# A change to a kernel

A Trainium2 kernel in raw Bass. Each change is traced through the code before it is run; then its result is given, and at the end why.

## The inputs

From the reference program:

~~~python
kernel_name = 'mk_decoder_preln_d1_seqx_r8_d90bc3'
~~~

The reference program's inputs, by name, type and shape:

~~~text
x: float32 [64, 64, 128]
ctx_1024: float32 [64, 64, 128]
L0_attn_W_DQ: float32 [128, 32]
L0_attn_b_DQ: float32 [32]
L0_attn_W_UQ: float32 [32, 1024]
L0_attn_b_UQ: float32 [1024]
L0_attn_W_DKV: float32 [128, 32]
L0_attn_b_DKV: float32 [32]
L0_attn_W_UK: float32 [32, 1024]
L0_attn_b_UK: float32 [1024]
L0_attn_W_UV: float32 [32, 1024]
L0_attn_b_UV: float32 [1024]
L0_attn_W_QR: float32 [32, 256]
L0_attn_b_QR: float32 [256]
L0_attn_W_KR: float32 [128, 32]
L0_attn_b_KR: float32 [32]
L0_attn_W_O: float32 [1024, 128]
L0_attn_b_O: float32 [128]
L0_xattn_Wg: float32 [128, 8]
L0_xattn_bg: float32 [8]
L0_xattn_W1: float32 [8, 128, 512]
L0_xattn_b1: float32 [8, 512]
L0_xattn_W2: float32 [8, 512, 128]
L0_xattn_b2: float32 [8, 128]
L0_ffn_gate_w: float32 [32, 128]
L0_ffn_gate_bias: float32 [32]
L0_ffn_w_gate: float32 [32, 64, 128]
L0_ffn_w_up: float32 [32, 64, 128]
L0_ffn_w_down: float32 [32, 128, 64]
L0_ffn_sh_gate: float32 [128, 128]
L0_ffn_sh_up: float32 [128, 128]
L0_ffn_sh_down: float32 [128, 128]
~~~

## The kernel

This version passes the check below. Parts that the changes do not touch are left out, as marked.

~~~python
import math
from contextlib import ExitStack
import concourse.bass as bass
from concourse import mybir
F32 = mybir.dt.float32
F32R = mybir.dt.float32r
U32 = mybir.dt.uint32
I32 = mybir.dt.int32
ALU = mybir.AluOpType
ACT = mybir.ActivationFunctionType
AX = mybir.AxisListType
ds = bass.ds
P = 128
T, D = 4096, 128
NT = T // P
ST = 512
NS = T // ST
TPS = ST // P
S = 64
SPT = P // S
H, DK, DC, DR = 8, 128, 32, 32
QR = DC + 1
KV = DC + DR
HP = H // 2
KR = S + QR
E1, F1 = 8, 512
FB = F1 // P
NC1 = E1 * FB
NBK = (2 * T + E1 * (ST - 1)) // ST
NCB = NBK * FB
E2, I2 = 32, 64
NP2 = E2 // 2
NC2 = NP2 + 1
# ... lines 34 to 40 stand in the diff
            cq=((-5, 0),), kvS=((-4, 0),), cqS=((-3, 0),), kvlo=((-3, 0),),
            keys=((-3, 0), (-3, 1), (-2, 2), (-2, 3)), kst=((-2, 0), (-2, 1), (-1, 2), (-1, 3)), v=((0, 0),), vh=((1, 0),))
LAG = dict(exp=1, sum=2, norm=3, pT=4, u=5, out=6, rstd=7, xs=9, scatter=10)
LEAD = 12
TAIL = 11
def head_steps(n, names):
    return [(name, (n - offset) // TPS, part) for name in names for offset, part in HEAD[name]
            if (n - offset) % TPS == 0 and 0 <= (n - offset) // TPS < NS]
SM_SCALE = 1.0 / math.sqrt(DK + DR)
HUGE = 1e30
LAG1, NB1, RB1, WB, XB, BB = 4, 6, 4, 3, 3, 6
LAG2, RB2, CB2, TB2 = 3, 4, 3, 5
SC = 4
BG = 2
# ... lines 55 to 61 left out
    def __init__(self, eng, sem, per=0):
        self.eng, self.sem, self.per, self.base, self.k = eng, sem, per, 0, 0
    def round(self, j):
        self.base, self.k = j * self.per, 0
    def done(self, ins):
        self.k += 1
        ins.then_inc(self.sem, 1)
        self.eng.wait_ge(self.sem, self.base + self.k)
    def end(self):
        assert self.k == self.per, (self.k, self.per)
def decoder_kernel(nc, x, ctx_in, W_DQ, b_DQ, W_UQ, b_UQ, W_DKV, b_DKV, W_UK, b_UK, W_UV, b_UV, W_QR, b_QR,
# ... lines 73 to 76 left out
    def row(ap):
        return ap.rearrange("(o n) -> o n", o=1)
    def col(ap):
        return ap.rearrange("(n o) -> n o", o=1)
    x_v, out_v, ctx_v = tiles(x), tiles(out), tiles(ctx_in)
    xs = nc.dram_tensor("x_sorted", (NBK * ST, D), F32, kind="Internal").ap()
# ... lines 83 to 85 left out
    with ExitStack() as stack:
        def allocator(st):
            return lambda name, shape, dt=F32: st.enter_context(nc.sbuf_tensor(name, shape, dt))
        sb = allocator(stack)
        bank = [stack.enter_context(nc.psum_tensor(f"bank{i}", [P, 512], F32)) for i in range(4)]
        score_banks = stack.enter_context(nc.psum_tensor("score_banks", [P, 2, 512], F32))
# ... lines 92 to 100 stand in the diff
        ident = sb("ident", [P, P])
        before = sb("before", [P, GR, GR])
        mhalf = sb("mhalf", [P, NT])
        meps = sb("meps", [P, TPS])
        spare = sb("spare", [P, 1])
        one = sb("one", [P, 1])
        warm = sb("warm", [P, 1])
        mv1 = sb("mv1", [P, NT, 2])
        nm1 = sb("nm1", [P, NT])
        wts = sb("wts", [P, NT, 2])
        posi = sb("posi", [P, NT, 2], U32)
# ... lines 112 to 118 stand in the diff
            kb = sb("kb", [P, HP])
            Nov = sb("Nov", [P, 2, D])
            obz = sb("obz", [P, D])
            wdqh, wdql = (sb(n, [P, KR], F32R) for n in ("wdqh", "wdql"))
            wkvh, wkvl = (sb(n, [P, 2 * KV], F32R) for n in ("wkvh", "wkvl"))
            bq = sb("bq", [KR, 1])
            bkv = sb("bkv", [2 * KV, 1])
            vf = sb("vf", [P, 2, TPS * SPT, 2, DC])
            lgt, pick, pick2, pa, pb = (sb(n, [P, NT, E1]) for n in ("lgt", "pick", "pick2", "pa", "pb"))
# ... lines 128 to 134 left out
            nblk, nexc, ninc, nbase = (sb(n, [P, E1]) for n in ("nblk", "nexc", "ninc", "nbase"))
# ... lines 136 to 182 stand in the diff
            h1h, h1l = (a(n, [P, NB1, ST], F32R) for n in ("h1h", "h1l"))
            yT = a("yT", [P, 2, ST])
# ... lines 185 to 195 stand in the diff
            accS = a("accS", [P, ST])
# ... lines 197 to 209 left out
        def gate_bank1(n):
# ... lines 211 to 220 stand in the diff
        s_xg = [sem(f"sorted_in{i}") for i in range(XB)]
        s_y = [sem(f"sorted_out{i}") for i in range(2)]
        s_sc = [sem(f"scattered{i}") for i in range(SC)]
        s_yg = [[sem(f"gathered{i}_{h}") for h in range(2)] for i in range(2)]
        s_pchain, s_dchain = sem("pool_chain"), sem("dve_chain")
        s_stat, s_rstd1 = sem("ln1_stats"), sem("ln1_rstd")
        s_ctp, s_cxT, s_lg1, s_lgt = (
            sem(n) for n in ("ctx_transposed", "ctxT", "router1_logits", "router1_logits_read"))
        s_shift, s_exp1 = sem("router1_shifted"), sem("router1_exp")
        s_picked, s_rank, s_pos, s_eb = (
# ... lines 231 to 237 stand in the diff
            "u_ps uh o_ps x1 bst mva eps rstd xs").split()}
        B = {n: sem("f1_" + n) for n in (
            "xT_ps xh xl up r hh hl dn yT yt_ps ysb w1h w1l w2h w2l").split()}
        F = {n: sem("f2_" + n) for n in (
            "up gate act rc t dn accS tp x2 cmb1 cmb bst pstat prstd pnb pxn pxT_ps fxh xT fxl lg sc cw c_ps cT "
            "chain").split()}
# ... lines 244 to 250 stand in the diff
                c = g % 4 * 4
                return [(hi[:, c:c + 4, :], lo[:, c:c + 4, :] if lo is not None else None, slice(0, 4))]
# ... lines 253 to 301 stand in the diff
                if b >= WB:
                    sp.wait_ge(B["w1l"], b - WB + 1)
                    sp.wait_ge(B["w2l"], b - WB + 1)
                if b >= BB:
                    sp.wait_ge(B["yT"], b - BB + 1)
# ... lines 307 to 325 left out
            for b in range(NBK):
                if b + XB < NBK:
                    load_sorted(b + XB)
                if b + WB < NBK:
# ... lines 330 to 335 stand in the diff
                sp.wait_ge(F["x2"], i + 1)
                sp.dma_start(out_v[:, i * TPS:(i + 1) * TPS, :], x_all[:, i * TPS:(i + 1) * TPS, :]).then_inc(s_out, 16)
            def spread_c(j):
                sp.wait_ge(F["cT"], j + 1)
                sp.dma_start(cs[j], cT[:, :]).then_inc(s_cs, 16)
                sp.wait_ge(s_cs, 16 * (j + 1))
                rows = cs[j].rearrange("(k q) t -> q k t", q=2)
                for g in range(NBG):
                    at = slice(g * BG, (g + 1) * BG)
# ... lines 345 to 359 left out
            sp.wait_ge(s_out, 16 * NS)
        @block.gpsimd
        def _(pool):
            ch = Chain(pool, s_pchain)
# ... lines 364 to 380 stand in the diff
            pool.affine_select(out=before[:, :, :], in_=before[:, :, :], compare_op=ALU.is_gt, fill=0.0,
                               base=0, pattern=[[1, GR], [-1, GR]], channel_multiplier=0).then_inc(s_consts, 1)
            pool.iota(thr[:, :], pattern=[[ST, E1]], base=0, channel_multiplier=0,
                      allow_small_or_imprecise_dtypes=True).then_inc(s_consts, 1)
            pool.iota(blk[:, :], pattern=[[1, NBK]], base=0, channel_multiplier=0,
                      allow_small_or_imprecise_dtypes=True).then_inc(s_consts, 1)
            pool.memset(onesM[:, :], 1.0).then_inc(s_consts, 1)
            ch.done(pool.memset(tri[:, :], 1.0))
# ... lines 389 to 402 stand in the diff
                pool.tensor_tensor(at, at, rden[:, n % NP, :, :].to_broadcast([P, H, S]), ALU.mult)\
                    .then_inc(A["p"], 1)
            def rstd_pair(m):
                pool.wait_ge(A["mva"], m + 1)
                at = mva[:, (m - 1) % 8:(m - 1) % 8 + 2, 1]
# ... lines 408 to 484 left out
        def _(act):
# ... lines 486 to 535 stand in the diff
                    ins.then_inc(A["xn"], 1)
            def head(name, m, part):
                q = m % 2
                if name == "xn":
                    normalise1(m, part)
                if name == "xh":
                    act.wait_ge(A["xT"], m + 1)
                    if m >= 1:
                        act.wait_ge(A["cq_ps"], m)
                    copy(xnh[:, :], bank[1][:, :]).then_inc(A["xh"], 1)
                if name == "kvS":
                    act.wait_ge(A["kv_ps"], m + 1)
                    act.activation(kvS[:, q, :], bank[2][:, :], ACT.Identity, bias=bkv[:, :])
                    act.activation(ckvD[:, q, :, :, :], bank[2][0:DC, :].rearrange("p (b s) -> p b s", s=S).unsqueeze(2)
                                   .to_broadcast([DC, TPS * SPT, 2, S]), ACT.Identity, bias=bkv[0:DC, :])\
                        .then_inc(A["kvh"], 1)
                if name == "cqS":
                    act.wait_ge(A["cq_ps"], m + 1)
                    if m >= 2:
                        act.wait_ge(A["s_ps"], (m - 1) * TPS)
                    act.activation(cq[:, q, :], bank[3][0:KR, :], ACT.Identity, bias=bq[:, :]).then_inc(A["cq"], 1)
                if name == "kst":
                    act.wait_ge(A["k_ps"], m * HP + part + 1)
                    if m >= 2 and part == 0:
                        act.wait_ge(A["s_ps"], (m - 1) * TPS)
                    act.activation(kst[:, q, part, :], bank[2 + part % 2][0:KR, :], ACT.Identity,
                                   bias=kb[0:KR, part:part + 1]).then_inc(A["kst"], 1)
                if name == "vh":
                    act.wait_ge(A["v_ps"], m + 1)
                    if m >= 2:
                        act.wait_ge(A["u_ps"], (m - 1) * TPS)
                    vp = bank[1][:, 0:TPS * SPT * DC].rearrange("p (b c) -> p b c", c=DC)
                    for j in range(2):
                        at = slice(j * S, (j + 1) * S)
                        ins = copy(vf[at, q, :, j, :], vp[at, :, :])
                    ins.then_inc(A["vh"], 1)
            act.wait_ge(s_rstd1, 1)
            def exponent(n):
                act.wait_ge(A["sm"], n + 1)
                at = sm[:, n % NP, :]
                act.activation(at, at, ACT.Exp, scale=SM_SCALE).then_inc(A["exp"], 1)
            def transposed_p(n):
                act.wait_ge(A["pT_ps"], n + 1)
                if n >= 1:
                    act.wait_ge(A["u_ps"], n)
                copy(ph[:, :], bank[6][:, :]).then_inc(A["ph"], 1)
            def values(n):
                act.wait_ge(A["u_ps"], n + 1)
                if n >= 1:
                    act.wait_ge(A["o_ps"], n)
# ... lines 586 to 600 stand in the diff
                act.wait_ge(B["xT_ps"], b + 1)
                if b >= 2:
                    act.wait_ge(B["up"], FB * (b - 1))
                copy(xh[:, b % 2, :], bank[6][:, :]).then_inc(B["xh"], 1)
# ... lines 605 to 649 left out
            def prep_c(j):
# ... lines 651 to 653 left out
                copy(cT[:, :], bank[7][0:E2, :]).then_inc(F["cT"], 1)
            def acc_out(j):
                act.wait_ge(F["dn"], (j + 1) * NC2)
# ... lines 657 to 662 stand in the diff
            prep_sc(0)
# ... lines 664 to 684 left out
        def _(dve):
            tt, ts = dve.tensor_tensor, dve.tensor_scalar
            ch = Chain(dve, s_dchain)
            dve.memset(obz[:, :], 0.0)
            dve.memset(GB[KV:P, :, :, :].bitcast(F32), 0.0)
            dve.memset(wdq_f[:, DC:S], 0.0)
            dve.memset(wdq_f[:, S + DC:KR], 0.0)
# ... lines 692 to 728 stand in the diff
                ch.done(dve.tensor_reduce(top[:, :, :], values, AX.X, ALU.max))
# ... lines 730 to 788 left out
            def head(name, m, part):
                q = m % 2
                if name == "xl":
                    dve.wait_ge(A["xh"], m + 1)
                    tt(xnl[:, :], bank[1][:, :], xnh[:, :].bitcast(F32), ALU.subtract).then_inc(A["xl"], 1)
                if name == "kvlo":
                    dve.wait_ge(A["kvh"], m + 1)
                    at = kvS[KV:2 * KV, q, :]
                    dve.scalar_tensor_tensor(at, bank[2][KV:2 * KV, :], bkv[KV:2 * KV, :], at.bitcast(F32),
                                             ALU.add, ALU.subtract).then_inc(A["kv"], 1)
# ... lines 799 to 857 left out
            for n in range(NCB):
# ... lines 859 to 862 left out
                    sorted_low(b + 1)
# ... lines 864 to 869 stand in the diff
                for c in range(2):
# ... lines 871 to 951 left out
            for i in range(NS):
                for p in range(NC2):
# ... lines 954 to 966 left out
                    else:
# ... lines 968 to 973 left out
                        tt(t_s[:, n % TB2, :], rc_s[:, m % CB2, :], bcb[:, p - 1, :], ALU.mult).then_inc(F["t"], 1)
            residual(NS - 1)
        @block.tensor
        def _(pe):
            mm = pe.matmul
# ... lines 979 to 1011 stand in the diff
                mm(dst, wqr_a[:, h, :, :].rearrange("p r c -> p (r c)"), ident[0:QR, 0:S], start=False, stop=True)
            for h in range(H):
# ... lines 1014 to 1047 stand in the diff
                return mm(dst, wl, xh, start=False, stop=stop)
            def blocks(ap, b):
                return ap.rearrange("p (c b s) -> p c b s", b=SPT, s=S)[:, :, b, :]
            def head(name, m, part):
                q = m % 2
                if name == "xT":
                    pe.wait_ge(A["xn"], m + 1)
                    if m >= 2:
                        pe.wait_ge(A["vh"], m - 1)
                    for t in range(TPS):
                        ins = transpose(bank[1][:, t * P:(t + 1) * P], xn[:, q, t, :])
# ... lines 1059 to 1064 stand in the diff
                if name == "cq":
                    if m >= 1:
                        pe.wait_ge(A["kst"], m * HP)
                    three(bank[3][0:KR, :], wdqh[:, :], wdql[:, :], xnh[:, :], xnl[:, :]).then_inc(A["cq_ps"], 1)
# ... lines 1069 to 1074 stand in the diff
                        pe.wait_ge(A["kst"], m * HP + part - 1)
                    dst = bank[2 + part % 2][0:KR, :]
# ... lines 1077 to 1085 left out
                                        ckvD[:, q, b, :, :].rearrange("p j s -> p (j s)"))
                    ins.then_inc(A["v_ps"], 1)
# ... lines 1088 to 1095 stand in the diff
                    ins = mm(bank[0][:, 0:D], uS[:, c, :], Nov[:, c, :], start=False, stop=(c == 1))
                ins.then_inc(A["o_ps"], 1)
            def transposed_p(n):
                pe.wait_ge(A["p"], n + 1)
                if n >= 1:
                    pe.wait_ge(A["ph"], n)
                for c in range(H // 2):
                    ins = transpose(bank[6][:, c * P:(c + 1) * P], sm[:, n % NP, c * P:(c + 1) * P])
                ins.then_inc(A["pT_ps"], 1)
# ... lines 1105 to 1118 left out
            def score(n):
# ... lines 1120 to 1125 left out
                for b in range(SPT):
                    at = slice(t * P + b * S, t * P + (b + 1) * S)
                    for j in range(2):
                        rows = slice(j * S, j * S + QR)
                        ins = mm(score_banks[b * S:(b + 1) * S, j, 0:HP * S].rearrange("p (k t) -> p k t", k=HP),
                                 cq[rows, m % 2, at], kst[rows, m % 2, :, at], start=True, stop=True)
# ... lines 1132 to 1137 stand in the diff
                    mm(bank[0][:, NT * E1:2 * NT * E1], onesM[:, :], chosen, start=True, stop=True).then_inc(s_rank, 1)
# ... lines 1139 to 1184 left out
            for n in range(NCB + LAG1 + 3):
# ... lines 1186 to 1190 left out
                if 0 <= n - LAG1 < NCB:
# ... lines 1192 to 1197 stand in the diff
                n, w = i * NC2 + p, weights_of(p)
                at = slice((i % 2) * ST, (i % 2 + 1) * ST)
# ... lines 1200 to 1236 left out
            def prep_c(j):
# ... lines 1238 to 1241 left out
                    ins = transpose(bank[7][0:E2, t * P:(t + 1) * P], cw[:, t, :])
# ... lines 1243 to 1248 stand in the diff
                for p in range(NC2):
# ... lines 1250 to 1285 left out
~~~

## The check

Each version is built for the chip and then run in the instruction-level simulator with its race detector on. The run must end, and the outputs must be finite and agree with the reference within bounds. A version can fail by a data race, a semaphore race, a deadlock, NaN or inf, wrong values, a read of memory that it has not written, or a refusal by the build. The simulator fills memory that was never written with NaN and refuses most reads of bytes that still belong to an earlier tile.

## Change 1, to the kernel above

~~~diff
--- before.py
+++ after.py
@@ -34,7 +34,7 @@
 GR, GE, TOPG = 8, 4, 4
 NG = NC2 // 4 * 3 + 1
 NP = 6
-RAWS = 5
+FB2 = (0, 1, 4, 5)
 SCALE2 = 2.5
 EPS = 1e-5
 HEAD = dict(xn=((-12, 0), (-11, 1), (-9, 2), (-9, 3)), xT=((-7, 0),), xh=((-6, 0),), xl=((-5, 0),), kv=((-5, 0),),
@@ -92,9 +92,6 @@
         bank += [score_banks[:, i, :] for i in range(2)]
         bank += [stack.enter_context(nc.psum_tensor(f"bank{i}", [P, 512], F32)) for i in range(6, 8)]
         x_all = sb("x_all", [P, NT, D])
-        Gh, Gl = (sb(n, [P, NC2, P], F32R) for n in ("Gh", "Gl"))
-        Uh, Ul = (sb(n, [P, NC2, P], F32R) for n in ("Uh", "Ul"))
-        Dn = sb("Dn", [P, NC2, P])
         bT = sb("bT", [P, E1, FB + 1])
         gwT = sb("gwT", [P, E2])
         gbias = sb("gbias", [P, E2])
@@ -112,7 +109,6 @@
         ebi = sb("ebi", [P, NBK], I32)
         wraw = sb("wraw", [P, WB, 2, F1])
         bcur = sb("bcur", [P, BB, FB + 1])
-        W1h, W1l, W2h, W2l = (sb(n, [P, 2, F1], F32R) for n in ("W1h", "W1l", "W2h", "W2l"))
         with ExitStack() as outer:
             sb = allocator(outer)
             GA, GB = (sb(n, [P, HP, 2, S], F32R) for n in ("GA", "GB"))
@@ -136,47 +132,44 @@
             ebf = sb("ebf", [P, NBK])
             tri = sb("tri", [P, P])
             onesM = sb("onesM", [P, P])
-            with ExitStack() as st:
-                a = allocator(st)
-                raw = a("raw", [P, RAWS, 4, P])
-                rsh = a("rsh", [P, 3, P])
-                wq_a, wk_a, wv_a = (a(n, [QR, H, DK]) for n in ("wq_a", "wk_a", "wv_a"))
-                wqr_a = a("wqr_a", [QR, H, 2, KV])
-                wo_a = a("wo_a", [P, H, D])
-                hq = a("hq", [P, H, S])
-                hkD = a("hkD", [P, H, 2, KV])
-                hkb = a("hkb", [P, H, 1])
-                hv = a("hv", [P, H, QR])
-                wdq_f, wkv_f = a("wdq_f", [P, KR]), a("wkv_f", [P, 2 * KV])
-                b1f = a("b1f", [NC1, P])
-                gwf = a("gwf", [E2, D])
-                bo_row = a("bo_row", [1, D])
-                brow, gbrow = a("brow", [1, E1]), a("gbrow", [1, E2])
-                bgb = a("bgb", [P, E1])
-                ones_r = a("ones_r", [1, P])
-                wg_a = a("wg_a", [P, E1])
-                b2r = a("b2r", [E1, D])
-                cst = wraw[:, 0:2, 0, :].rearrange("p b (t d) -> p b t d", t=TPS)
-                cxT = (hq[:, :, :].rearrange("p h c -> p (h c)"),
-                       hkD[:, 0:4, :, :].rearrange("p h r c -> p (h r c)"))
-                st6 = pick[:, :, 0:6]
-            with ExitStack() as st:
-                a = allocator(st)
-                xn = a("xn", [P, 2, TPS, D])
-                xnh, xnl = (a(n, [P, ST], F32R) for n in ("xnh", "xnl"))
-                cq = a("cq", [KR, 2, ST])
-                kvS = a("kvS", [2 * KV, 2, ST], F32R)
-                ckvD = a("ckvD", [DC, 2, TPS * SPT, 2, S])
-                kst = a("kst", [KR, 2, HP, ST])
-                smax, ssum, rden = (a(n, [P, NP, H, 1]) for n in ("smax", "ssum", "rden"))
-                sm = a("sm", [P, NP, H * S])
-                ph = a("ph", [P, H * S])
-                uS = a("uS", [P, 2, P])
-                st6a = a("st6a", [P, 2, 6])
-                mva = a("mva", [P, 8, 2])
-                xsb = a("xsb", [P, SC, D])
+            a = sb
+            ctxb = a("ctxb", [P, NS, TPS, P])
+            cxT = a("cxT", [P, 2, ST])
+            wq_a, wk_a, wv_a = (a(n, [QR, H, DK]) for n in ("wq_a", "wk_a", "wv_a"))
+            wqr_a = a("wqr_a", [QR, H, 2, KV])
+            wo_a = a("wo_a", [P, H, D])
+            hq = a("hq", [P, H, S])
+            hkD = a("hkD", [P, H, 2, KV])
+            hkb = a("hkb", [P, H, 1])
+            hv = a("hv", [P, H, QR])
+            wdq_f, wkv_f = a("wdq_f", [P, KR]), a("wkv_f", [P, 2 * KV])
+            b1f = a("b1f", [NC1, P])
+            gwf = a("gwf", [E2, D])
+            bo_row = a("bo_row", [1, D])
+            brow, gbrow = a("brow", [1, E1]), a("gbrow", [1, E2])
+            bgb = a("bgb", [P, E1])
+            ones_r = a("ones_r", [1, P])
+            wg_a = a("wg_a", [P, E1])
+            b2r = a("b2r", [E1, D])
+            st6 = pick[:, :, 0:6]
+            xn = a("xn", [P, 2, TPS, D])
+            xnh, xnl = (a(n, [P, ST], F32R) for n in ("xnh", "xnl"))
+            cq = a("cq", [KR, 2, ST])
+            kvS = a("kvS", [2 * KV, 2, ST], F32R)
+            ckvD = a("ckvD", [DC, 2, TPS * SPT, 2, S])
+            kst = a("kst", [KR, 2, HP, ST])
+            smax, ssum, rden = (a(n, [P, NP, H, 1]) for n in ("smax", "ssum", "rden"))
+            sm = a("sm", [P, NP, H * S])
+            ph = a("ph", [P, H * S])
+            uS = a("uS", [P, 2, P])
+            st6a = a("st6a", [P, 2, 6])
+            mva = a("mva", [P, 8, 2])
+            xsb = a("xsb", [P, SC, D])
+        late = stack.enter_context(ExitStack())
+        bcb = allocator(late)("bcb", [P, NP2, ST])
         with ExitStack() as st:
             a = allocator(st)
+            W1h, W1l, W2h, W2l = (a(n, [P, 2, F1], F32R) for n in ("W1h", "W1l", "W2h", "W2l"))
             xg = a("xg", [P, XB, TPS, D])
             xh, xl = (a(n, [P, 2, ST], F32R) for n in ("xh", "xl"))
             r1 = a("r1", [P, RB1, ST])
@@ -185,11 +178,13 @@
             ysb = a("ysb", [P, 2, TPS, D])
         with ExitStack() as st:
             a = allocator(st)
+            Gh, Gl = (a(n, [P, NC2, P], F32R) for n in ("Gh", "Gl"))
+            Uh, Ul = (a(n, [P, NC2, P], F32R) for n in ("Uh", "Ul"))
+            Dn = a("Dn", [P, NC2, P])
             yg = a("yg", [P, 2, TPS, 2, D])
             fxh, fxl = (a(n, [P, 2 * ST], F32R) for n in ("fxh", "fxl"))
             cT = a("cT", [E2, ST])
             cw = a("cw", [P, TPS, E2])
-            bcb = a("bcb", [P, NP2, ST])
             r_s = a("r_s", [P, RB2, ST])
             rc_s = a("rc_s", [P, CB2, ST])
             t_s = a("t_s", [P, TB2, ST])
@@ -211,10 +206,11 @@
             return bank[(0, 1, 4, 5)[n % 4]]
         def sem(name):
             return stack.enter_context(nc.semaphore(name))
-        s_small, s_xin, s_rsh = (sem(n) for n in ("small_in", "x_in", "raw_shared_in"))
-        s_raw = [sem(f"raw_in{i}") for i in range(RAWS)]
-        s_ctx = [sem(f"ctx_in{i}") for i in range(2)]
-        s_consts = sem("consts")
+        s_small, s_heads, s_proj, s_split = (sem(n) for n in ("small_in", "heads_in", "proj_in", "split_in"))
+        s_xin = [sem(f"x_in{i}") for i in range(2)]
+        s_late = sem("f2_weights_in")
+        s_ctx = [sem(f"ctx_in{i}") for i in range(NS)]
+        s_ident, s_consts = sem("ident"), sem("consts")
         s_zsrc, s_zero = sem("zeros_made"), sem("scratch_zeroed")
         s_w = [sem(f"expert_in{i}") for i in range(WB)]
         s_b = [sem(f"expert_bias_in{i}") for i in range(BB)]
@@ -231,7 +227,7 @@
             sem(n) for n in ("router1_picked", "router1_ranks", "router1_positions", "block_experts"))
         s_rows, s_rowsS = sem("rows_spread"), sem("rows_read")
         s_hps, s_hT, s_gps, s_G = (sem(n) for n in ("heads_transposed", "hT", "absorbed", "absorbed_read"))
-        s_gsplit, s_orow = sem("attn_weights_split"), sem("orow")
+        s_gsplit, s_gb, s_orow = sem("attn_weights_split"), sem("keys_low"), sem("orow")
         s_f2ps, s_f2h, s_f2l = sem("f2_transposed"), sem("f2_high"), sem("f2_low")
         A = {n: sem("at_" + n) for n in (
             "xn xb xT xh xl kv_ps kvh kv cq_ps cq k_ps kst v_ps vh s_ps max sm exp sum rden p pT_ps ph "
@@ -244,7 +240,8 @@
         s_cs = sem("c_rows_out")
         s_bc = [sem(f"c_broadcast{g}") for g in range(4)]
         s_out = sem("out_done")
-        N_SMALL = 16 * (4 + 3 + 2 + 2 + 2 + 4 + 4 + 7)
+        N_SMALL = 16 * (2 + 4 + 7)
+        NX, N_CONSTS = 8, 9
         def f2_dst(g):
             if g < NG - 1:
                 hi, lo = ((Gh, Gl), (Uh, Ul), (Dn, None))[g // 4]
@@ -253,49 +250,50 @@
             return [(hi[:, NP2:NC2, :], lo[:, NP2:NC2, :] if lo is not None else None, slice(n, n + 1))
                     for n, (hi, lo) in enumerate(((Gh, Gl), (Uh, Ul), (Dn, None)))]
         def f2_bank(g):
-            return bank[6 + g % 2][:, :].rearrange("p (a b) -> p a b", a=4)
+            return bank[FB2[g % 4]][:, :].rearrange("p (a b) -> p a b", a=4)
+        def f2_raw(g):
+            return bcb[:, g, :].rearrange("p (a b) -> p a b", a=4)
         def apart(dve):
             dve.memset(spare[:, :], 0.0)
         block = stack.enter_context(nc.Block())
         @block.sync
         def _(sp):
+            def load_x(part):
+                t = (slice(0, NX), slice(NX, NT))[part]
+                sp.dma_start(x_all[:, t, :], x_v[:, t, :]).then_inc(s_xin[part], 16)
             def load_ctx(i):
-                sp.dma_start(cst[:, i % 2, :, :], ctx_v[:, i * TPS:(i + 1) * TPS, :]).then_inc(s_ctx[i % 2], 16)
-            def load_raw(g):
-                w, e = (w_gate, w_up, w_down)[g // 4], slice(g % 4 * 8, g % 4 * 8 + 8)
-                if g < 8:
-                    dst, src = raw[:, g % RAWS, :, :], w[e].rearrange("e i h -> (e i) h").rearrange(
-                        "(j p) h -> p j h", p=P)
-                else:
-                    dst = raw[:, g % RAWS, :, :].rearrange("p b h -> p (b h)").rearrange("p (e i) -> p e i", e=8)
-                    src = w[e].rearrange("e h i -> h e i")
-                sp.dma_start(dst, src).then_inc(s_raw[g % RAWS], 16)
-            for g in range(RAWS):
-                load_raw(g)
-            for g in range(RAWS, NG - 1):
-                sp.wait_ge(s_f2ps, g - RAWS + 1)
-                load_raw(g)
-                if g == 6:
-                    for k in range(2):
-                        t = slice(k * NT // 2, (k + 1) * NT // 2)
-                        sp.dma_start(x_all[:, t, :], x_v[:, t, :]).then_inc(s_xin, 16)
-                if g == 8:
-                    for dst, w in ((wq_a, W_UQ), (wk_a, W_UK), (wv_a, W_UV)):
-                        sp.dma_start(dst[0:DC, :, :], w.rearrange("c (h k) -> c h k", h=H)).then_inc(s_small, 16)
-                    sp.dma_start(wo_a[:, :, :], W_O.rearrange("(h k) d -> k h d", h=H)).then_inc(s_small, 16)
-                if g == 10:
-                    for n, sh in enumerate((sh_gate, sh_up, sh_down)):
-                        sp.dma_start(rsh[:, n, :], sh).then_inc(s_rsh, 16)
-                    load_ctx(0)
-                    load_ctx(1)
+                sp.dma_start(ctxb[:, i, :, :], ctx_v[:, i * TPS:(i + 1) * TPS, :]).then_inc(s_ctx[i], 16)
+            for dst, w in ((wq_a, W_UQ), (wk_a, W_UK), (wv_a, W_UV)):
+                sp.dma_start(dst[0:DC, :, :], w.rearrange("c (h k) -> c h k", h=H)).then_inc(s_heads, 16)
+            load_x(0)
+            load_ctx(0)
+            for r in range(2):
+                sp.dma_start(wqr_a[0:DC, :, r, DC:KV], W_QR.rearrange("c (h r) -> c h r", h=H)).then_inc(s_proj, 16)
+            load_ctx(1)
+            for r in range(2):
+                sp.dma_start(wqr_a[DC:QR, :, r, DC:KV], b_QR.rearrange("(o h r) -> o h r", o=1, h=H))\
+                    .then_inc(s_proj, 16)
+            sp.dma_start(wo_a[:, :, :], W_O.rearrange("(h k) d -> k h d", h=H)).then_inc(s_proj, 16)
+            for i in range(2, 4):
+                load_ctx(i)
+            load_x(1)
+            for i in range(4, NS):
+                load_ctx(i)
             sp.wait_ge(s_zsrc, 1)
             sp.dma_start(xs_v.rearrange("b p t d -> p b (t d)"),
                          wraw[:, WB - 1, 0, :].unsqueeze(1).to_broadcast([P, NBK, F1])).then_inc(s_zero, 16)
-            for i in range(2, NS):
-                sp.wait_ge(s_ctp, i - 1)
-                load_ctx(i)
-            sp.wait_ge(s_ctp, NS)
             sp.wait_ge(s_eb, 1)
+            def load_raw(g):
+                if g == NG - 1:
+                    for n, sh in enumerate((sh_gate, sh_up, sh_down)):
+                        sp.dma_start(f2_raw(g)[:, n, :], sh).then_inc(s_late, 16)
+                    return
+                w, e = (w_gate, w_up, w_down)[g // 4], slice(g % 4 * 8, g % 4 * 8 + 8)
+                if g < 8:
+                    dst, src = f2_raw(g), w[e].rearrange("e i h -> (e i) h").rearrange("(j p) h -> p j h", p=P)
+                else:
+                    dst, src = bcb[:, g, :].rearrange("p (e i) -> p e i", e=8), w[e].rearrange("e h i -> h e i")
+                sp.dma_start(dst, src).then_inc(s_late, 16)
             def load_expert(b):
                 if b == WB - 1:
                     sp.wait_ge(s_zero, 16)
@@ -330,6 +328,8 @@
                     load_expert(b + WB)
                 if b >= 2:
                     store_sorted(b - 2)
+                if 4 <= b < 4 + NG:
+                    load_raw(b - 4)
             for b in range(NBK - 2, NBK):
                 store_sorted(b)
             def store_out(i):
@@ -364,17 +364,28 @@
             def split(high, low, src):
                 ch.done(pool.tensor_scalar(high, src, 1.0, 0.0, ALU.mult, ALU.add))
                 return pool.tensor_tensor(low, src, high.bitcast(F32), ALU.subtract)
+            ch.done(pool.memset(ident[:, :], 0.0))
+            pool.affine_select(out=ident[:, :], in_=ident[:, :], compare_op=ALU.not_equal, fill=1.0, base=0,
+                               pattern=[[-1, P]], channel_multiplier=1).then_inc(s_ident, 1)
             pool.memset(wqr_a[:, :, :, 0:DC], 0.0).then_inc(s_consts, 1)
             pool.memset(hq[:, :, :], 0.0)
             pool.memset(hkD[:, :, :, :], 0.0).then_inc(s_consts, 1)
+            pool.memset(meps[:, :], EPS)
+            pool.memset(mhalf[:, :], -0.5)
+            pool.memset(one[:, :], 1.0)
+            pool.memset(wraw[:, WB - 1, 0, :], 0.0).then_inc(s_zsrc, 1)
+            def rstd1(part):
+                pool.wait_ge(s_stat, part + 1)
+                t = (slice(0, NX), slice(NX, NT))[part]
+                ch.done(pool.tensor_scalar(mv1[:, t, 1:2], mv1[:, t, 1:2], EPS, 1.0, ALU.add, ALU.mult))
+                ch.done(pool.tensor_tensor(mv1[:, t, 1], mv1[:, t, 1], mhalf[:, t], ALU.pow))
+                ch.done(pool.tensor_tensor(nm1[:, t], mv1[:, t, 0], mv1[:, t, 1], ALU.mult))
+                pool.tensor_scalar(nm1[:, t], nm1[:, t], -1.0, 0.0, ALU.mult, ALU.add).then_inc(s_rstd1, 1)
+            pool.wait_ge(s_split, 16 * 4)
+            split(wdqh[:, :], wdql[:, :], wdq_f[:, :])
+            split(wkvh[:, :], wkvl[:, :], wkv_f[:, :]).then_inc(s_gsplit, 1)
+            rstd1(0)
             pool.memset(ones_r[:, :], 1.0).then_inc(s_consts, 1)
-            pool.memset(wraw[:, WB - 1, 0, :], 0.0).then_inc(s_zsrc, 1)
-            pool.memset(meps[:, :], EPS).then_inc(s_consts, 1)
-            pool.memset(mhalf[:, :], -0.5).then_inc(s_consts, 1)
-            ch.done(pool.memset(one[:, :], 1.0))
-            ch.done(pool.memset(ident[:, :], 0.0))
-            pool.affine_select(out=ident[:, :], in_=ident[:, :], compare_op=ALU.not_equal, fill=1.0, base=0,
-                               pattern=[[-1, P]], channel_multiplier=1).then_inc(s_consts, 1)
             pool.iota(rev[:, :], pattern=[[-1, E1]], base=E1, channel_multiplier=0,
                       allow_small_or_imprecise_dtypes=True).then_inc(s_consts, 1)
             ch.done(pool.memset(before[:, :, :], 1.0))
@@ -389,14 +400,7 @@
             pool.affine_select(out=tri[:, :], in_=tri[:, :], compare_op=ALU.is_gt, fill=0.0, base=0,
                                pattern=[[1, P]], channel_multiplier=-1).then_inc(s_consts, 1)
             pool.memset(vf[:, :, :, :, :], 0.0)
-            pool.wait_ge(s_stat, 1)
-            ch.done(pool.tensor_scalar(mv1[:, :, 1:2], mv1[:, :, 1:2], EPS, 1.0, ALU.add, ALU.mult))
-            ch.done(pool.tensor_tensor(mv1[:, :, 1], mv1[:, :, 1], mhalf[:, :], ALU.pow))
-            ch.done(pool.tensor_tensor(nm1[:, :], mv1[:, :, 0], mv1[:, :, 1], ALU.mult))
-            pool.tensor_scalar(nm1[:, :], nm1[:, :], -1.0, 0.0, ALU.mult, ALU.add).then_inc(s_rstd1, 1)
-            pool.wait_ge(s_small, N_SMALL)
-            split(wdqh[:, :], wdql[:, :], wdq_f[:, :])
-            split(wkvh[:, :], wkvl[:, :], wkv_f[:, :]).then_inc(s_gsplit, 1)
+            rstd1(1)
             def normalise_p(n):
                 pool.wait_ge(A["rden"], n + 1)
                 at = sm[:, n % NP, :].rearrange("p (h t) -> p h t", h=H)
@@ -486,50 +490,57 @@
             def copy(dst, src):
                 return act.activation(dst, src, ACT.Copy)
             for dst, b in ((wq_a, b_UQ), (wk_a, b_UK), (wv_a, b_UV)):
-                act.dma_start(dst[DC:QR, :, :], b.rearrange("(o h k) -> o h k", o=1, h=H)).then_inc(s_small, 16)
+                act.dma_start(dst[DC:QR, :, :], b.rearrange("(o h k) -> o h k", o=1, h=H)).then_inc(s_heads, 16)
             wkv_v = wkv_f[:, :].rearrange("p (r k) -> p r k", r=2)
-            small = [(wdq_f[:, 0:DC], W_DQ),
-                     (wdq_f[:, S:S + DC], W_DQ),
-                     (wkv_v[:, :, 0:DC], W_DKV.unsqueeze(1).to_broadcast([P, 2, DC])),
-                     (wkv_v[:, :, DC:KV], W_KR.unsqueeze(1).to_broadcast([P, 2, DR]))]
-            small += [(bq[r * S:r * S + DC, :], col(b_DQ)) for r in range(2)]
+            for dst, src in ((wdq_f[:, 0:DC], W_DQ), (wdq_f[:, S:S + DC], W_DQ),
+                             (wkv_v[:, :, 0:DC], W_DKV.unsqueeze(1).to_broadcast([P, 2, DC])),
+                             (wkv_v[:, :, DC:KV], W_KR.unsqueeze(1).to_broadcast([P, 2, DR]))):
+                act.dma_start(dst, src).then_inc(s_split, 16)
+            small = [(wg_a[:, :], Wg)]
             small += [(bkv[r * KV:r * KV + DC, :], col(b_DKV)) for r in range(2)]
             small += [(bkv[r * KV + DC:(r + 1) * KV, :], col(b_KR)) for r in range(2)]
-            small += [(wqr_a[0:DC, :, r, DC:KV], W_QR.rearrange("c (h r) -> c h r", h=H)) for r in range(2)]
-            small += [(wqr_a[DC:QR, :, r, DC:KV], b_QR.rearrange("(o h r) -> o h r", o=1, h=H)) for r in range(2)]
-            small += [(wg_a[:, :], Wg), (bo_row[:, :], row(b_O)),
-                      (brow[:, :], row(bg)), (gbrow[:, :], row(gate_bias)),
+            small += [(bq[r * S:r * S + DC, :], col(b_DQ)) for r in range(2)]
+            small += [(brow[:, :], row(bg)), (bo_row[:, :], row(b_O)), (gbrow[:, :], row(gate_bias)),
                       (b1f[:, :], b1.rearrange("e (b p) -> (e b) p", p=P)), (gwf[:, :], gate_w), (b2r[:, :], b2)]
             for dst, src in small:
                 act.dma_start(dst, src).then_inc(s_small, 16)
-            act.wait_ge(s_rows, 1)
-            copy(gbias[:, :], bank[7][:, 64:64 + E2])
-            copy(bgb[:, :], bank[7][:, 128:128 + E1])
-            copy(bT[:, :, 0:FB], bank[6][:, 0:NC1].rearrange("p (e c) -> p e c", c=FB))
-            copy(bT[:, :, FB:FB + 1], bank[6][:, 192:192 + E1].unsqueeze(2))
-            copy(gwT[:, :], bank[6][:, 128:128 + E2]).then_inc(s_rowsS, 1)
             heads = [bank[3 + n][:, 0:H * QR].rearrange("p (h c) -> p h c", h=H) for n in range(3)]
             act.wait_ge(s_hps, 1)
-            act.wait_ge(s_consts, 12)
+            act.wait_ge(s_consts, 2)
             copy(hq[:, :, 0:QR], heads[0]).then_inc(s_hT, 1)
             act.wait_ge(s_hps, 2)
             copy(hkb[:, :, :], heads[1][:, :, DC:QR])
             copy(hkD[:, :, :, 0:DC], heads[1][:, :, 0:DC].unsqueeze(2).to_broadcast([P, H, 2, DC])).then_inc(s_hT, 1)
             act.wait_ge(s_hps, 3)
             copy(hv[:, :, :], heads[2]).then_inc(s_hT, 1)
+            def context(i):
+                act.wait_ge(s_ctp, i + 1)
+                if i >= 2:
+                    act.wait_ge(s_lg1, i - 1)
+                copy(cxT[:, i % 2, :], bank[i % 2][:, :]).then_inc(s_cxT, 1)
+            context(0)
+            context(1)
             act.wait_ge(s_gps, 1)
             copy(GA[:, :, :, :].rearrange("p k j c -> p j k c"),
                  bank[3][:, :].rearrange("p (j k c) -> p j k c", j=2, k=HP)).then_inc(s_G, 1)
             copy(kb[:, :], bank[4][:, 0:HP]).then_inc(s_G, 1)
+            context(2)
             act.wait_ge(s_gps, 2)
             copy(Nov[:, :, :], bank[7][:, 0:2 * D].rearrange("p (k d) -> p k d", k=2)).then_inc(s_G, 1)
-            for i in range(NS):
-                act.wait_ge(s_ctp, i + 1)
-                copy(cxT[i % 2], bank[i % 2][:, :]).then_inc(s_cxT, 1)
+            for i in range(3, NS):
+                context(i)
+            act.wait_ge(s_rows, 1)
+            copy(bgb[:, :], bank[6][:, 48:48 + E1]).then_inc(s_rowsS, 1)
+            copy(gbias[:, :], bank[6][:, 64:64 + E2])
+            copy(bT[:, :, 0:FB], bank[6][:, 0:NC1].rearrange("p (e c) -> p e c", c=FB))
+            copy(bT[:, :, FB:FB + 1], bank[6][:, 192:192 + E1].unsqueeze(2))
+            copy(gwT[:, :], bank[6][:, 128:128 + E2]).then_inc(s_rowsS, 1)
             def normalise1(m, t):
                 if m >= 2 and t == 0:
                     act.wait_ge(A["xT"], m - 1)
                 at = m * TPS + t
+                if at == NX:
+                    act.wait_ge(s_rstd1, 2)
                 ins = act.activation(xn[:, m % 2, t, :], x_all[:, at, :], ACT.Identity, bias=nm1[:, at:at + 1],
                                      scale=mv1[:, at, 1:2])
                 if t == TPS - 1:
@@ -586,15 +597,15 @@
                 copy(uS[:, :, :], bank[7][:, 0:2 * P].rearrange("p (k t) -> p k t", t=P)).then_inc(A["uh"], 1)
             act.wait_ge(s_rstd1, 1)
             for n in range(-LEAD, NT + TAIL):
+                for step in head_steps(n, ("vh", "kst", "kvS", "cqS", "xh", "xn")):
+                    head(*step)
+                if 0 <= n - LAG["pT"] < NT:
+                    transposed_p(n - LAG["pT"])
                 if 0 <= n - LAG["exp"] < NT:
                     exponent(n - LAG["exp"])
                 if n == 3:
                     act.wait_ge(s_shift, 1)
                     act.activation(second[:, :, :], second[:, :, :], ACT.Exp).then_inc(s_exp1, 1)
-                for step in head_steps(n, ("vh", "kst", "kvS", "cqS", "xh", "xn")):
-                    head(*step)
-                if 0 <= n - LAG["pT"] < NT:
-                    transposed_p(n - LAG["pT"])
                 if 0 <= n - LAG["u"] < NT:
                     values(n - LAG["u"])
             def sorted_high(b):
@@ -657,6 +668,11 @@
                 if j >= 1:
                     act.wait_ge(F["tp"], j)
                 copy(accS[:, :], bank[6][:, :]).then_inc(F["accS"], 1)
+            for g in (*range(8), NG - 1):
+                act.wait_ge(s_f2ps, g + 1)
+                for hi, lo, part in f2_dst(g):
+                    ins = copy(hi, f2_bank(g)[:, part, :])
+                ins.then_inc(s_f2h, 1)
             act.activation(warm[:, :], one[:, :], ACT.Sigmoid)
             normalise(0)
             prep_x(0)
@@ -692,37 +708,24 @@
             dve.memset(bq[KR - 1:KR, :], 1.0)
             ch.done(dve.memset(bq[DC:S, :], 0.0))
             dve.memset(bq[DC:QR, :], 1.0)
-            for g in range(NG):
-                dve.wait_ge(s_f2ps, g + 1)
-                for hi, lo, part in f2_dst(g):
-                    ins = dve.tensor_copy(hi, f2_bank(g)[:, part, :])
-                if g // 4 == 2:
-                    ins.then_inc(s_f2l, 1)
-                    continue
-                ins.then_inc(s_f2h, 1)
-                dve.wait_ge(s_f2h, g + 1 if g < 8 else 9)
-                for hi, lo, part in f2_dst(g):
-                    if lo is not None:
-                        ins = tt(lo, f2_bank(g)[:, part, :], hi.bitcast(F32), ALU.subtract)
-                ins.then_inc(s_f2l, 1)
-            for t in range(NT):
-                if t == 0:
-                    dve.wait_ge(s_xin, 16 * 2)
-                ins = dve.bn_stats(st6[:, t, :], x_all[:, t, :])
-            ch.done(ins)
-            for t in range(NT):
-                ins = dve.bn_aggr(mv1[:, t, :], st6[:, t, :])
-            ins.then_inc(s_stat, 1)
+            for part, tiles_ in enumerate((range(0, NX), range(NX, NT))):
+                dve.wait_ge(s_xin[part], 16)
+                for t in tiles_:
+                    ins = dve.bn_stats(st6[:, t, :], x_all[:, t, :])
+                ch.done(ins)
+                for t in tiles_:
+                    ins = dve.bn_aggr(mv1[:, t, :], st6[:, t, :])
+                ins.then_inc(s_stat, 1)
             dve.wait_ge(s_G, 1)
             tt(GB[0:KV, :, :, :].rearrange("p k j c -> p j k c"),
                bank[3][0:KV, :].rearrange("p (j k c) -> p j k c", j=2, k=HP),
-               GA[0:KV, :, :, :].rearrange("p k j c -> p j k c").bitcast(F32), ALU.subtract).then_inc(s_gsplit, 1)
+               GA[0:KV, :, :, :].rearrange("p k j c -> p j k c").bitcast(F32), ALU.subtract).then_inc(s_gb, 1)
             dve.wait_ge(s_small, N_SMALL)
-            dve.wait_ge(s_gps, 2)
-            tt(obz[0:1, :], bank[6][0:1, 256:256 + D], bo_row[:, :], ALU.add).then_inc(s_orow, 1)
+            dve.wait_ge(s_G, 3)
+            tt(obz[0:1, :], bank[7][0:1, 256:256 + D], bo_row[:, :], ALU.add).then_inc(s_orow, 1)
             dve.wait_ge(s_rowsS, 1)
             dve.wait_ge(s_lg1, NS)
-            tt(lgt[:, :, :], bank[2][:, 0:NT * E1].rearrange("p (t e) -> p t e", t=NT),
+            tt(lgt[:, :, :], bank[5][:, 0:NT * E1].rearrange("p (t e) -> p t e", t=NT),
                bgb[:, :].unsqueeze(1).to_broadcast([P, NT, E1]), ALU.add).then_inc(s_lgt, 1)
             rev_b = rev[:, :].unsqueeze(1).to_broadcast([P, NT, E1])
             def first_of(dst, values, top, k):
@@ -864,6 +867,17 @@
                 dve.wait_ge(B["hh"], n + 1)
                 tt(h1l[:, n % NB1, :], r1[:, n % RB1, :], h1h[:, n % NB1, :].bitcast(F32), ALU.subtract)\
                     .then_inc(B["hl"], 1)
+            for g in range(NG):
+                dve.wait_ge(s_f2ps, g + 1)
+                if g // 4 == 2:
+                    for hi, lo, part in f2_dst(g):
+                        ins = dve.tensor_copy(hi, f2_bank(g)[:, part, :])
+                else:
+                    dve.wait_ge(s_f2h, g + 1 if g < 8 else 9)
+                    for hi, lo, part in f2_dst(g):
+                        if lo is not None:
+                            ins = tt(lo, f2_bank(g)[:, part, :], hi.bitcast(F32), ALU.subtract)
+                ins.then_inc(s_f2l, 1)
             pc = Chain(dve, F["chain"])
             def combine(j, h):
                 dve.wait_ge(s_yg[j % 2][h], 64 * (j // 2 + 1))
@@ -979,33 +993,30 @@
             def transpose(dst, src):
                 n = src.shape[0]
                 return pe.transpose(dst, src, ident[0:n, 0:n])
-            pe.wait_ge(s_consts, 12)
-            for g in range(NG):
-                if g < NG - 1:
-                    pe.wait_ge(s_raw[g % RAWS], 16 * (g // RAWS + 1))
-                else:
-                    pe.wait_ge(s_rsh, 16 * 3)
-                if g >= 2:
-                    pe.wait_ge(s_f2l, g - 1)
-                if g < NG - 1:
-                    for c in range(4):
-                        ins = transpose(f2_bank(g)[:, c, :], raw[:, g % RAWS, c, :])
-                else:
-                    for c in range(3):
-                        ins = transpose(f2_bank(g)[:, c, :], rsh[:, c, :])
-                ins.then_inc(s_f2ps, 1)
-            pe.wait_ge(s_small, N_SMALL)
-            pe.wait_ge(s_f2l, NG)
-            for at, r in ((64, gbrow), (128, brow)):
-                mm(bank[7][:, at:at + r.shape[1]], ones_r[:, :], r[:, :], start=True, stop=True)
-            transpose(bank[6][:, 0:NC1], b1f[:, :])
-            transpose(bank[6][:, 192:192 + E1], b2r[:, :])
-            transpose(bank[6][:, 128:128 + E2], gwf[:, :]).then_inc(s_rows, 1)
+            pe.wait_ge(s_ident, 1)
+            pe.wait_ge(s_heads, 16 * 6)
             for n, w in enumerate((wq_a, wk_a, wv_a)):
                 for h in range(H):
                     ins = transpose(bank[3 + n][:, h * QR:(h + 1) * QR], w[:, h, :])
                 ins.then_inc(s_hps, 1)
+            def context(i):
+                pe.wait_ge(s_ctx[i], 16)
+                if i >= 2:
+                    pe.wait_ge(s_cxT, i - 1)
+                for t in range(TPS):
+                    ins = transpose(bank[i % 2][:, t * P:(t + 1) * P], ctxb[:, i, t, :])
+                ins.then_inc(s_ctp, 1)
+            def logits1(i):
+                pe.wait_ge(s_cxT, i + 1)
+                for t in range(TPS):
+                    at = (i * TPS + t) * E1
+                    ins = mm(bank[5][:, at:at + E1], cxT[:, i % 2, t * P:(t + 1) * P], wg_a[:, :], start=True, stop=True)
+                ins.then_inc(s_lg1, 1)
+            context(0)
+            context(1)
             pe.wait_ge(s_hT, 3)
+            pe.wait_ge(s_consts, 2)
+            pe.wait_ge(s_proj, 16 * 5)
             for h in range(H):
                 dst = bank[3][:, h * S:(h + 1) * S]
                 mm(dst, hkD[:, h, :, :].rearrange("p r c -> p (r c)"), hq[:, h, :], start=True, stop=False)
@@ -1014,34 +1025,25 @@
                 j, k = h // HP, h % HP
                 ins = mm(bank[4][j * S:(j + 1) * S, k:k + 1], hq[:, h, :], hkb[:, h, :], start=True, stop=True)
             ins.then_inc(s_gps, 1)
-            pe.wait_ge(s_rowsS, 1)
+            pe.wait_ge(s_small, N_SMALL)
+            logits1(0)
+            context(2)
             for h in range(H):
                 mm(bank[7][h % 4 * DC:(h % 4 + 1) * DC, h // 4 * D:(h // 4 + 1) * D], hv[:, h, 0:DC], wo_a[:, h, :],
                    start=True, stop=True)
             for h in range(H):
-                ins = mm(bank[6][0:1, 256:256 + D], hv[:, h, DC:QR], wo_a[:, h, :], start=(h == 0), stop=(h == H - 1))
+                ins = mm(bank[7][0:1, 256:256 + D], hv[:, h, DC:QR], wo_a[:, h, :], start=(h == 0), stop=(h == H - 1))
             ins.then_inc(s_gps, 1)
-            def context(i):
-                pe.wait_ge(s_ctx[i % 2], 16 * (i // 2 + 1))
-                if i >= 2:
-                    pe.wait_ge(s_cxT, i - 1)
-                for t in range(TPS):
-                    ins = transpose(bank[i % 2][:, t * P:(t + 1) * P], cst[:, i % 2, t, :])
-                ins.then_inc(s_ctp, 1)
-            context(0)
-            for i in range(NS):
-                if i + 1 < NS:
-                    context(i + 1)
-                pe.wait_ge(s_cxT, i + 1)
-                for t in range(TPS):
-                    at = (i * TPS + t) * E1
-                    ins = mm(bank[2][:, at:at + E1], cxT[i % 2][:, t * P:(t + 1) * P], wg_a[:, :],
-                             start=True, stop=True)
-                ins.then_inc(s_lg1, 1)
-            pe.wait_ge(s_orow, 1)
-            pe.wait_ge(s_G, 3)
-            pe.wait_ge(s_lgt, 1)
-            pe.wait_ge(s_gsplit, 2)
+            for i in range(1, NS):
+                logits1(i)
+                if i + 2 < NS:
+                    context(i + 2)
+            pe.wait_ge(s_consts, N_CONSTS)
+            for at, r in ((64, gbrow), (48, brow)):
+                mm(bank[6][:, at:at + r.shape[1]], ones_r[:, :], r[:, :], start=True, stop=True)
+            transpose(bank[6][:, 0:NC1], b1f[:, :])
+            transpose(bank[6][:, 192:192 + E1], b2r[:, :])
+            transpose(bank[6][:, 128:128 + E2], gwf[:, :]).then_inc(s_rows, 1)
             def three(dst, wh, wl, xh, xl, start=True, stop=True):
                 mm(dst, wh, xh, start=start, stop=False)
                 mm(dst, wh, xl, start=False, stop=False)
@@ -1059,6 +1061,8 @@
                     ins.then_inc(A["xT"], 1)
                 if name == "kv":
                     pe.wait_ge(A["xl"], m + 1)
+                    if m == 0:
+                        pe.wait_ge(s_gsplit, 1)
                     if m >= 1:
                         pe.wait_ge(A["kst"], (m - 1) * HP + 3)
                     three(bank[2][:, :], wkvh[:, :], wkvl[:, :], xnh[:, :], xnl[:, :]).then_inc(A["kv_ps"], 1)
@@ -1069,6 +1073,8 @@
                 if name == "keys":
                     if part == 0:
                         pe.wait_ge(A["kv"], m + 1)
+                        if m == 0:
+                            pe.wait_ge(s_gb, 1)
                     if part == 1:
                         pe.wait_ge(A["cq"], m + 1)
                     if part >= 2:
@@ -1088,8 +1094,12 @@
             def output(n):
                 if n == 0:
                     pe.wait_ge(s_pos, 1)
+                    pe.wait_ge(s_orow, 1)
+                    pe.wait_ge(s_G, 3)
                 else:
                     pe.wait_ge(A["x1"], n)
+                for c in range(3):
+                    mm(bank[0][:, (c + 1) * D:(c + 2) * D], tri[:, :], onesM[:, :], start=True, stop=True)
                 pe.wait_ge(A["uh"], n + 1)
                 mm(bank[0][:, 0:D], onesM[:, :], obz[:, :], start=True, stop=False)
                 for c in range(2):
@@ -1132,6 +1142,7 @@
                 ins.then_inc(A["s_ps"], 1)
             for n in range(-LEAD, NT + TAIL):
                 if n == 0:
+                    pe.wait_ge(s_lgt, 1)
                     pe.wait_ge(s_picked, 1)
                     chosen = lgt[:, :, :].rearrange("p t e -> p (t e)")
                     mm(bank[0][:, 0:NT * E1], tri[:, :], chosen, start=True, stop=True)
@@ -1192,6 +1203,13 @@
                     expert_down(n - LAG1)
                 if c == 1 and 0 <= b - 2 < NBK:
                     to_tokens1(b - 2)
+            pe.wait_ge(s_late, 16 * (NG - 1 + 3))
+            for g in range(NG):
+                if g >= 4:
+                    pe.wait_ge(s_f2l, g - 3)
+                for c in range(4 if g < NG - 1 else 3):
+                    ins = transpose(f2_bank(g)[:, c, :], f2_raw(g)[:, c, :])
+                ins.then_inc(s_f2ps, 1)
             def weights_of(p):
                 return NP2 if p == 0 else p - 1
             def up_product(i, p):
@@ -1243,6 +1261,7 @@
                 ins.then_inc(F["c_ps"], 1)
             prep_x(0)
             prep_logits(0)
+            pe.wait_ge(s_f2l, NG)
             up_product(0, 0)
             prep_c(0)
             for i in range(NS):
~~~

### Trace

1. The hunks in order.
 - `RAWS` goes, and `FB2 = (0, 1, 4, 5)` names the banks for the F2 weight transposes.
 - `Gh/Gl/Uh/Ul/Dn` move to the last stage and `W1h..W2l` to the expert stage. The setup buffers join the attention buffers in `outer`; `ctxb` holds all 8 context tiles and `cxT` is real. `bcb` is allocated in `late`.
 - Semaphores: `s_heads`, `s_proj`, `s_split`, `s_xin[2]`, `s_late`, `s_ctx[8]`, `s_ident` and `s_gb` are new; `N_SMALL` and `N_CONSTS` are set.
 - SP: new load order, with `load_raw` issued in the expert loop at b = 4 and later.
 - Pool: `ident` first, `split` of `wdq_f` and `wkv_f` early, `rstd1` in two parts.
 - ACT: four DMAs on `s_split`, `context(i)` copies, row copies later, loop order changed, F2 high copies late.
 - DVE: the F2 loop moves late, statistics in two parts, `s_gb`, orow from bank 7, logits from bank 5.
 - PE: new setup order, `s_late` transposes, three extra matmuls in `output`, `s_lgt` at n = 0, `s_f2l` before `up_product`.

2. Space. In `outer` plus permanent: `x_all` 16 KiB, `wraw` 12, `ctxb` 16, `cxT` 4, the three `w*_a` 12, `wqr_a` and `wo_a` 8, `hq/hkD/hv` about 7, `kst` 16, `sm` 12, `ckvD` 8, `xn/xnh/xnl/cq/kvS` 16, the rest about 31. That is near 160 KiB, against about 208 KiB usable. The later stages lose more than they gain. No refusal is visible here.

3. Semaphore totals. `s_consts` on Pool: `wqr_a` 1, `hkD` 2, `ones_r` 3, `rev` 4, `before` 5, `thr` 6, `blk` 7, `onesM` 8, `tri` 9. That equals `N_CONSTS = 9`. `s_heads`: 3 on SP and 3 on ACT make `16 * 6`. `s_proj`: 2 + 2 + 1 = 5 transfers. `s_small`: `Wg` 1, `bkv` 4, `bq` 2, then 6 more make 13 = 2 + 4 + 7. `s_late`: 12 + 3 = 15 = `NG - 1 + 3` with `NG = 17 // 4 * 3 + 1 = 13`. Every count agrees and every wait takes the full sum.

4. Context loop. Tile 0 goes to bank 0, tile 1 to bank 1; tile 2 waits `s_cxT >= 1` before rewriting bank 0. ACT's copy of tile 2 waits `s_lg1 >= 1` before rewriting `cxT[:, 0]`. On PE, `logits1(0)` precedes `context(2)`, and for i = 5 `logits1(5)` precedes `context(7)`, the last. ACT takes `s_gps` 1 between contexts 1 and 2; PE issues that group before `logits1(0)`. No cycle appears.

5. Bank 5 now holds the logits. Its earlier content, the third head transpose, is read by `copy(hv...)`, which raises `s_hT` to 3, and PE waits for 3. Logits fill `NT * E1 = 256` columns. The new `pe.wait_ge(s_lgt, 1)` at n = 0 holds later PE writes until DVE has read them. This one closes.

6. Bank 6 rows: columns 0:32, 48:56, 64:96, 128:160 and 192:200 are disjoint, each a complete group. DVE takes `bgb` at `s_rowsS` 1, which is set by that copy itself. Bank 7 column 256:384 holds orow beside `Nov` at 0:256, and DVE's `s_G >= 3` puts its read after ACT's copy, so the two readers do not meet.

7. Extra matmuls in `output`: `bank[0][:, (c + 1) * D:(c + 2) * D]` covers 128:512 with `start=True`. Would the flag damage the real sum? All three come before the obz matmul, itself `start=True`, so the real group is opened afterwards. The wait on `A["x1"]` (or `s_pos` for n = 0) stands ahead of them. Harmless.

8. DVE and Pool setup. The removed Pool order was `pool.wait_ge(s_stat, 1)`, the rstd chain, `pool.wait_ge(s_small, N_SMALL)`, then `split(wdqh[:, :], wdql[:, :], wdq_f[:, :])`. The new order is `pool.wait_ge(s_split, 16 * 4)` and then the split; `rstd1(0)`, which holds the first `s_stat` wait, now comes after it.
 Who writes `wdq_f`? It is [128, 97]. ACT's DMAs fill columns 0:32 and 64:96. The other 33 columns come from DVE: `dve.memset(wdq_f[:, DC:S], 0.0)` (32:64) and `dve.memset(wdq_f[:, S + DC:KR], 0.0)` (96:97). The split reads all 97 columns.

9. Is there any path from those memsets to the Pool read? Neither memset carries a `then_inc`. DVE's following `ch.done(dve.memset(bq[DC:S, :], 0.0))` increments `s_dchain`, and Pool's chain is on `s_pchain`. Pool before the split waits only on `s_pchain` and `s_split`. `s_split` is raised only by four ACT DMAs, issued with no wait on DVE. The first DVE increment that reaches Pool is `s_stat`, waited on after the split. The Trainium skill's overview page says engines run their own streams and meet only through semaphores, so nothing orders this pair. The old `s_stat` wait covered it, because the statistics follow the memsets on DVE.

10. Would the race show as NaN instead? DVE reaches the memsets as its third and fourth instructions, while `s_split` needs four DMA completions of about 2 µs each in fixed cost. The values would most likely be present. The missing order remains on every schedule. The split of `wkv_f` is different: its DMAs cover all 128 columns (0:32 and 32:64 of each half), so `s_split` suffices there.

11. The other DVE memsets: `bq` is read by ACT after `s_rstd1`, which follows `s_stat`; `GB` is covered by `s_gb`; `obz` by `s_orow`. `vf`, memset by Pool before `rstd1(1)`, is covered by ACT's `s_rstd1 >= 2` at tile 8, before the first `vh`. Only `wdq_f` lost its order.

12. Late F2 part: group 4 waits `s_f2l >= 1` for bank 0 again, and the final `s_f2l >= 13` precedes `up_product`. Some neighbouring expert lines are left out, so bank reuse at that boundary is not settled; it comes much later in any case.

13. Weighing: the `wdq_f` access pair is unordered on every schedule and occurs in the first microseconds, ahead of anything in the late stages. With the race detector on, the forecast is a data race between DVE's memsets and Pool's first split.

Verdict before the run: it fails with a data race (chance of passing: 6 in 100).

### Result

The version failed with a data race.

~~~text
RaceCondition: Single-core race (core 0)
READ(wdq_f) without proper synchronization with prior op WRITE(wdq_f) which is DVE instruction #3, but this READ is only synchronized with DVE instructions through #0.
Prior Instruction I-3679 : DVE Memset out=[dt.float32@wdq_f_set+32:[[97, 128], [1, 32]]] mode=Const constant=0 
Current Instruction I-1045 :  PL TensorScalarPtr wait:S[split_in]>=64 out=[dt.float32r@wdqh_set:[[97, 128], [1, 97]]] in=[dt.float32@wdq_f_set:[[97, 128], [1, 97]], 1, 0] op0=AluOpType.mult reverse0=False op1=AluOpType.add reverse1=False apply_transpose=False is_tensor_scalar_addr=False is_scalar_tensor_tensor=False is_tensor_tensor_scan=False negate_second_output=False  update:S[pool_chain]++1
~~~

## Trying a fix

Steps 8 and 9 found this fault. DVE instruction #3 is the memset of `wdq_f` columns 32:64; the Pool read holds only `split_in` at 64 and knows DVE through #0. The repair must order both pad memsets before the first split; `s_dchain` at 1 does so.

~~~diff
--- before.py
+++ after.py
@@ -382,4 +382,5 @@
                 ch.done(pool.tensor_tensor(nm1[:, t], mv1[:, t, 0], mv1[:, t, 1], ALU.mult))
                 pool.tensor_scalar(nm1[:, t], nm1[:, t], -1.0, 0.0, ALU.mult, ALU.add).then_inc(s_rstd1, 1)
+            pool.wait_ge(s_dchain, 1)
             pool.wait_ge(s_split, 16 * 4)
             split(wdqh[:, :], wdql[:, :], wdq_f[:, :])
~~~

The first `ch.done` on DVE follows both `wdq_f` memsets, so count 1 covers them. DVE waits for nothing before it, so no deadlock arises, and every later chain increment is ordered after the first, which keeps the wait free of a semaphore race. No semaphore or space is added. The remaining risk is a second fault hidden behind this early one, most likely in the regrouped buffers, bank reuse or left-out lines of the late stages. Chance of passing: 77 in 100.

The patched version passed the check.

The run confirms that one wait on DVE's first counted chain step orders the `wdq_f` zero fills before the split; it separates no other hunk of the change, and the patched version was not run on a chip. The patch cures the fault. It gives up little: Pool also waits for two `bq` memsets, `dve.memset(bq[KR - 1:KR, :], 1.0)` and the `bq[DC:S]` one. The early split stays, and the printed code shows no other place to mend.

## Why change 1 failed

The deciding rule is in the Trainium skill's overview: engines synchronize only through semaphores. Before the change, `pool.wait_ge(s_stat, 1)` stood ahead of the split and protected these columns, because the statistics follow the memsets on DVE. A chip has no order here either; stale columns in `wdqh` are possible, though DVE's early position makes them improbable (not run).

The trace in hindsight. The forecast of the failure was right, and steps 8 and 9 decided it. Step 3 has one false clause, that every wait takes the full sum: `act.wait_ge(s_consts, 2)` and the first `s_consts` wait on PE, `pe.wait_ge(s_consts, 2)`, take 2 of the 9. That is enough for `wqr_a`, `hq` and `hkD`: the first two increments come from the `wqr_a` and `hkD` memsets, and the uncounted `hq` memset stands between them on Pool. This does not touch the forecast.

Step 12 rested on left-out lines at the boundary from the expert stage. The patched version keeps that code and passed, which settles that doubt for the simulator. Step 10's timing estimate was not run.

To carry over. When a consumer is moved ahead of a wait on another engine, list every writer of every column it reads, zero fills of padding included, and check that each writer on another engine or in a DMA still has a semaphore path to it; a full count on the DMA semaphore covers the columns those DMAs write and whatever was ordered before their issue.
